# A change to a kernel

A Trainium2 kernel in Tile for eight cores. Each change is traced through the code before it is run; then its result is given, and at the end why.

## The inputs

From the reference program:

~~~python
kernel_name = 'mk_decoder_postln_d1_seqx_r8_268561'
~~~

The reference program's inputs, by name, type and shape, before any split over the cores:

~~~text
x: bfloat16 [16, 128, 256]
ctx_2048: bfloat16 [16, 128, 256]
L0_attn_Wq: bfloat16 [256, 256]
L0_attn_bq: bfloat16 [256]
L0_attn_Wk: bfloat16 [64, 256]
L0_attn_bk: bfloat16 [64]
L0_attn_Wv: bfloat16 [64, 256]
L0_attn_bv: bfloat16 [64]
L0_attn_Wo: bfloat16 [256, 256]
L0_attn_bo: bfloat16 [256]
L0_attn_q_gain: bfloat16 [16]
L0_xattn_time_decay: bfloat16 [256]
L0_xattn_time_first: bfloat16 [256]
L0_ffn_up_weight: bfloat16 [1024, 256]
L0_ffn_down_weight: bfloat16 [256, 1024]
L0_ffn_up_scale: bfloat16 [1024]
L0_ffn_down_scale: bfloat16 [256]
L0_ffn_output_scale: bfloat16 [1]
~~~

## The kernel

This version passes the check below. Lines that stand in the diff are not repeated here, as marked.

~~~python
import numpy as np
import ml_dtypes
from concourse import mybir
BF = mybir.dt.bfloat16
F32 = mybir.dt.float32
ALU = mybir.AluOpType
ACTF = mybir.ActivationFunctionType
AX = mybir.AxisListType
BIG = -1.0e30
NEG = -1.0e38
def input_shard_spec():
    s = ("core_a", "core_b", "hbm")
    return {"x": (s, None, None), "ctx_2048": (s, None, None)}
def _consts():
    bf = ml_dtypes.bfloat16
    p = np.arange(128)
    inv = 1.0 / 10000.0 ** (np.arange(0, 16, 2, dtype=np.float32) / 16)
    fr = np.outer(p.astype(np.float32), inv).astype(np.float32)
    cos, sin = np.cos(fr), np.sin(fr)
    rope = np.zeros((128, 2, 20, 16), np.float32)
    rope[:, 0, :, :8] = cos[:, None]
# ... lines 22 to 37 stand in the diff
            sel[pp * 4 + 2 * gp + 1, pp * 2 + gp, 64:128] = 1.0
# ... lines 39 to 48 stand in the diff
    out = outs[0]
    cst = {k: nc.inline_tensor(v, name="c_" + k) for k, v in _consts().items()}
    V, S, G, T = nc.vector, nc.scalar, nc.gpsimd, nc.tensor
    ld, la, lg = nc.sync.dma_start, nc.scalar.dma_start, nc.gpsimd.dma_start
# ... lines 53 to 59 stand in the diff
        wkv = cp.tile([128, 256], BF, name="wkv")
        wo = cp.tile([128, 2, 256], BF, name="wo")
        up = cp.tile([128, 8, 256], BF, name="up")
        dn = cp.tile([128, 2, 1024], BF, name="dn")
        rope = cp.tile([128, 2, 20, 16], BF, name="rope")
        sel = cp.tile([128, 12, 128], BF, name="sel")
        brow = cp.tile([128, 640], BF, name="brow")
        rows = cp.tile([4, 128], BF, name="rows")
        gain = cp.tile([128, 16], BF, name="gain")
        usb = cp.tile([128, 1024], BF, name="usb")
# ... lines 70 to 110 stand in the diff
            V.memset(va[b][:], 0.0)
            V.memset(va[b][0:64, :, 0, 16:17], 1.0)
            V.memset(va[b][64:128, :, 1, 16:17], 1.0)
            V.memset(vb[b][:, :, 16:17], 1.0)
        xT = [cp.tile([128, 2, 192], BF, name=f"xT{b}") for b in range(2)]
        wT = cp.tile([128, 2, 384], BF, name="wT")
# ... lines 117 to 134 stand in the diff
            T.matmul(pq[:, 0:384], lhsT=xT[b][:, 1, 64:192], rhs=wT[:, 1, :], start=False, stop=False)
            T.matmul(pq[:, 0:384], lhsT=ones[:], rhs=brow[:, 0:384], start=False, stop=False)
# ... lines 137 to 191 stand in the diff
            pa_ = ps.tile([128, 2, 4, 64], F32, tag="sc", name="pa_")
            for p in range(2):
                T.matmul(pa_[:, p], lhsT=qT[b][:, 0, 2 * p:2 * p + 2, :], rhs=ka[b][:], start=True, stop=True)
            V.tensor_reduce(out=nm[b][:, 0, 0:8].rearrange("p (a g) -> p a g", a=2), in_=pa_[:], axis=AX.X,
                            op=ALU.max, negate=True)
            for p in range(2):
                pb_ = ps.tile([128, 4, 128], F32, tag="sc", name="pb_")
                T.matmul(pb_[:], lhsT=qT[b][:, 1, 2 * p:2 * p + 2, :], rhs=kb[b][:], start=True, stop=True)
                V.tensor_reduce(out=nm[b][:, 1, 4 * p:4 * p + 4], in_=pb_[:], axis=AX.X, op=ALU.max, negate=True)
        def softmax_av(b):
# ... lines 202 to 208 stand in the diff
            po = ps.tile([128, 2, 2, 4, 17], F32, tag="acc", name="po")
            pst = ps.tile([128, 2, 4, 64], F32, tag="st", name="pst")
            for gp in range(2):
                T.matmul(pst[:, gp], lhsT=ka[b][:, 2 * gp:2 * gp + 2, :], rhs=qT[b][:, 0],
                         start=(gp == 0), stop=False)
            for gp in range(2):
                for p in range(2):
                    T.matmul(pst[:, gp, 2 * p:2 * p + 2, :], lhsT=sel[:, p * 2 + gp, :], rhs=mts[0][:],
# ... lines 217 to 226 stand in the diff
                    T.matmul(pst[:, i], lhsT=kb[b][:, 2 * gp + i, :], rhs=qT[b][:, 1],
                             start=(i == 0), stop=False)
                for i in range(2):
# ... lines 230 to 240 stand in the diff
            V.reciprocal(out=rec[:], in_=pov[:, :, 16])
            on = wk.tile([128, 2, 128], BF, name="on")
            V.tensor_mul(out=on[:].rearrange("q c (h d) -> q (c h) d", d=16), in0=pov[:, :, 0:16],
# ... lines 244 to 258 stand in the diff
        def prep_up():
            for t in range(2):
# ... lines 261 to 270 stand in the diff
                pt = ps.tile([128, 2, 256], BF, tag="tp", name="pt")
# ... lines 272 to 298 stand in the diff
                G.memset(wneg[:, t, 127:128], NEG)
        def prep_wo():
            wop = cp.tile([128, 2, 2, 128], BF, name="wop")
            for e in range(2):
                for a in range(2):
                    G.tensor_copy(out=wop[:, e, :, a * 64:a * 64 + 64].rearrange("p x (g d) -> p x g d", g=4),
                                  in_=wo[:, e, :].rearrange("p (g a x d) -> p a x g d", g=4, a=2, x=2)[:, a])
# ... lines 306 to 312 stand in the diff
        ab = [cp.tile([128, 2, 258], BF, name=f"ab{b}") for b in range(2)]
        for b in range(2):
            G.memset(z[b][:, 0:1], NEG)
            G.memset(ab[b][:, :, 0:2], 0.0)
        def wkv_layer(b):
# ... lines 318 to 371 stand in the diff
            for hh in range(2):
                ph = ps.tile([128, 4, 128], F32, tag=("sc", "st")[hh], name="ph")
                for i in range(4):
                    h = hh * 4 + i
# ... lines 376 to 401 stand in the diff
                incs.append(cc_.remote_dma_broadcast_einops(every[b][:], mine[b][:], remote_sem=cc_.sems[b],
                                                            repeat="R p f -> S p R f"))
            for b in range(2):
                cc_.wait_inc(cc_.sems[b], incs[b], acquire=[every[b][:]])
        for b in range(2):
            for h in range(2):
                (nc.sync, nc.scalar)[h].dma_start(
                    out=out[:].rearrange("(r b) p d -> b p r d", b=2)[b, :, 4 * h:4 * h + 4, :],
                    in_=every[b][:, 4 * h:4 * h + 4, :])
~~~

## The check

Each version is built for the chip and then run in the instruction-level simulator with its race detector on. The run must end, and the outputs must be finite and agree with the reference within bounds. A version can fail by a data race, a semaphore race, a deadlock, NaN or inf, wrong values, a read of memory that it has not written, or a refusal by the build. The simulator fills memory that was never written with NaN and refuses most reads of bytes that still belong to an earlier tile. Tile gives a tile its slot at its first write; tiles of one tag take their slots in the order in which the code first writes them, while other ready work may be reordered; a deadlock over slots is found when the kernel is built.

## Change 1, to the kernel above

~~~diff
--- before.py
+++ after.py
@@ -22,16 +22,13 @@
     rope[:, 0, :, 8:] = cos[:, None]
     rope[:, 1, :, :8] = sin[:, None]
     rope[:, 1, :, 8:] = -sin[:, None]
-    ident = np.eye(128, dtype=np.float32)
+    rope[:, :, 16:20] *= 4.0
     r = np.arange(64)
-    tail = np.zeros((128, 1088), np.float32)
-    for blk in range(8):
-        if blk < 4:
-            c = ((p[:, None] % 64) == r[None]).astype(np.float32)
-        else:
-            c = np.where((p[:, None] % 64) > r[None], BIG, 0.0)
-        tail[:, blk * 128 + 64:blk * 128 + 128] = c
-    sel = np.zeros((128, 12, 128), np.float32)
+    im = np.zeros((128, 256), np.float32)
+    im[:, 0:128] = np.eye(128)
+    im[:, 128:192] = (p[:, None] % 64) == r[None]
+    im[:, 192:256] = np.where((p[:, None] % 64) > r[None], BIG, 0.0)
+    sel = np.zeros((8, 12, 128), np.float32)
     for pp in range(2):
         for gp in range(2):
             sel[pp * 4 + 2 * gp, pp * 2 + gp, 0:64] = 1.0
@@ -39,10 +36,9 @@
         for g in range(4):
             sel[pp * 4 + g, 4 + pp * 4 + g, :] = 1.0
     return {
-        "ident": ident.astype(bf),
+        "im": im.astype(bf),
         "rope": rope.reshape(128, 640).astype(bf),
-        "tail": tail.astype(bf),
-        "sel": sel.reshape(128, 1536).astype(bf),
+        "sel": sel.reshape(8, 1536).astype(bf),
     }
 def kernel(tc, ins, outs):
     nc = tc.nc
@@ -53,7 +49,8 @@
     inp = {k: v[:] for k, v in ins.items()}
     with tc.sbuf_pool(name="cp", bufs=1) as cp, tc.sbuf_pool(name="wk", bufs=2) as wk, \
             tc.psum_pool(name="ps", bufs=2) as ps:
-        ident = cp.tile([128, 128], BF, name="ident")
+        im = cp.tile([128, 256], BF, name="im")
+        ident = im[:, 0:128]
         xt = cp.tile([128, 2, 256], BF, name="xt")
         ct = cp.tile([128, 2, 256], BF, name="ct")
         wq = cp.tile([128, 2, 256], BF, name="wq")
@@ -70,41 +67,40 @@
         dsb = cp.tile([128, 256], BF, name="dsb")
         osb = cp.tile([128, 1], BF, name="osb")
         tk = [cp.tile([128, 1088], BF, name=f"tk{b}") for b in range(2)]
-        G.memset(brow[:], 0.0)
+        V.memset(brow[:], 0.0)
         ld(out=xt[:], in_=inp["x"].rearrange("b p d -> p b d"))
         la(out=wq[:], in_=inp["L0_attn_Wq"].rearrange("(t p) d -> p t d", p=128))
-        ld(out=ident[:], in_=cst["ident"][:])
+        ld(out=im[:], in_=cst["im"][:])
         la(out=wkv[0:64, :], in_=inp["L0_attn_Wk"])
         ld(out=wkv[64:128, :], in_=inp["L0_attn_Wv"])
+        S.preload_act_table_set("natural_log_exp_and_others")
         lg(out=brow[0:1, 0:256], in_=inp["L0_attn_bq"].unsqueeze(0))
         lg(out=brow[0:1, 256:320], in_=inp["L0_attn_bk"].unsqueeze(0))
         lg(out=brow[0:1, 320:384], in_=inp["L0_attn_bv"].unsqueeze(0))
+        lg(out=gain[:], in_=inp["L0_attn_q_gain"].partition_broadcast(128))
         ld(out=rope[:].rearrange("p a h d -> p (a h d)"), in_=cst["rope"][:])
-        ld(out=gain[:], in_=inp["L0_attn_q_gain"].partition_broadcast(128))
-        for b in range(2):
-            ld(out=tk[b][:], in_=cst["tail"][:])
-        ld(out=sel[:].rearrange("p a k -> p (a k)"), in_=cst["sel"][:])
         ld(out=up[:], in_=inp["L0_ffn_up_weight"].rearrange("(t p) d -> p t d", p=128))
-        lg(out=brow[0:1, 384:640], in_=inp["L0_attn_bo"].unsqueeze(0))
+        ld(out=usb[:], in_=inp["L0_ffn_up_scale"].partition_broadcast(128))
         ld(out=wo[:], in_=inp["L0_attn_Wo"].rearrange("(t p) d -> p t d", p=128))
         ld(out=dn[:], in_=inp["L0_ffn_down_weight"].rearrange("(t p) d -> p t d", p=128))
         ld(out=ct[:], in_=inp["ctx_2048"].rearrange("b p d -> p b d"))
-        ld(out=rows[0:2, :], in_=inp["L0_xattn_time_decay"].rearrange("(a p) -> a p", p=128))
-        ld(out=rows[2:4, :], in_=inp["L0_xattn_time_first"].rearrange("(a p) -> a p", p=128))
-        ld(out=usb[:], in_=inp["L0_ffn_up_scale"].partition_broadcast(128))
         ld(out=dsb[:], in_=inp["L0_ffn_down_scale"].partition_broadcast(128))
-        ld(out=osb[:], in_=inp["L0_ffn_output_scale"].partition_broadcast(128))
+        lg(out=osb[:], in_=inp["L0_ffn_output_scale"].partition_broadcast(128))
         ones = cp.tile([128, 128], BF, name="ones")
         V.memset(ones[:], 1.0)
-        mhalf = cp.tile([128, 1], F32, name="mhalf")
-        V.memset(mhalf[:], -0.5)
-        epsq = cp.tile([128, 1], F32, name="epsq")
-        V.memset(epsq[:], 1.1920929e-07)
+        eps = cp.tile([128, 2], F32, name="eps")
+        V.memset(eps[:, 0:1], 16 * 1.1920929e-07)
+        V.memset(eps[:, 1:2], 1e-5)
         nm = [cp.tile([128, 2, 128], BF, name=f"nm{b}") for b in range(2)]
         ka = [cp.tile([128, 4, 64], BF, name=f"ka{b}") for b in range(2)]
         kb = [cp.tile([128, 4, 128], BF, name=f"kb{b}") for b in range(2)]
         va = [cp.tile([128, 2, 2, 17], BF, name=f"va{b}") for b in range(2)]
         vb = [cp.tile([128, 4, 17], BF, name=f"vb{b}") for b in range(2)]
+        V.memset(sel[:], 0.0)
+        lg(out=sel[0:8].rearrange("p a k -> p (a k)"), in_=cst["sel"][:])
+        lg(out=brow[0:1, 384:640], in_=inp["L0_attn_bo"].unsqueeze(0))
+        lg(out=rows[0:2, :], in_=inp["L0_xattn_time_decay"].rearrange("(a p) -> a p", p=128))
+        lg(out=rows[2:4, :], in_=inp["L0_xattn_time_first"].rearrange("(a p) -> a p", p=128))
         for b in range(2):
             V.memset(nm[b][:], 0.0)
             V.memset(kb[b][64:128, :, 0:64], 0.0)
@@ -117,18 +113,21 @@
         for b in range(2):
             pt = ps.tile([128, 2, 128], BF, tag="tp", name="pt")
             for t in range(2):
-                T.transpose(pt[:, t, :], xt[:, b, t * 128:(t + 1) * 128], ident[:])
+                T.transpose(pt[:, t, :], xt[:, b, t * 128:(t + 1) * 128], ident)
             V.tensor_copy(out=xT[b][:, :, 64:192], in_=pt[:])
             V.tensor_copy(out=xT[b][:, :, 0:64], in_=pt[:, :, 0:64])
         for t in range(2):
             pt = ps.tile([128, 384], BF, tag=("sc", "st")[t], name="pt")
             for e in range(2):
-                T.transpose(pt[:, e * 128:(e + 1) * 128], wq[:, e, t * 128:(t + 1) * 128], ident[:])
-            T.transpose(pt[:, 256:384], wkv[:, t * 128:(t + 1) * 128], ident[:])
+                T.transpose(pt[:, e * 128:(e + 1) * 128], wq[:, e, t * 128:(t + 1) * 128], ident)
+            T.transpose(pt[:, 256:384], wkv[:, t * 128:(t + 1) * 128], ident)
             S.copy(out=wT[:, t, :], in_=pt[:])
+        for b in range(2):
+            for c in range(2):
+                V.tensor_copy(out=tk[b][:, c * 512:c * 512 + 512].rearrange("p (j x) -> p j x", x=128)[:, :, 64:128],
+                              in_=im[:, 128 + c * 64:192 + c * 64].unsqueeze(1).to_broadcast([128, 4, 64]))
         qkb = [cp.tile([128, 20, 16], BF, name=f"qkb{b}") for b in range(2)]
-        rr = cp.tile([128, 2, 20], F32, name="rr")
-        ss = cp.tile([128, 2, 20], F32, name="ss")
+        pqs = []
         for b in range(2):
             pq = ps.tile([128, 448], F32, tag="acc", name="pq")
             T.matmul(pq[:, 0:384], lhsT=xT[b][:, 0, 64:192], rhs=wT[:, 0, :], start=True, stop=False)
@@ -137,55 +136,64 @@
             for t in range(2):
                 T.matmul(pq[:, 384:448], lhsT=xT[b][:, t, 0:128], rhs=wT[:, t, 320:384], start=False, stop=False)
             T.matmul(pq[:, 384:448], lhsT=ones[:], rhs=brow[:, 320:384], start=False, stop=True)
+            pqs.append(pq)
+        def head_norm(b):
+            pq = pqs[b]
+            V.tensor_copy(out=qkb[b][:].rearrange("p h d -> p (h d)"), in_=pq[:, 0:320])
             sq = wk.tile([128, 320], F32, name="sq")
+            ss = wk.tile([128, 20], F32, name="ss")
+            rr = wk.tile([128, 20], F32, name="rr")
             S.activation(out=sq[:], in_=pq[:, 0:320], func=ACTF.Square)
-            V.tensor_copy(out=qkb[b][:].rearrange("p h d -> p (h d)"), in_=pq[:, 0:320])
-            V.tensor_reduce(out=ss[:, b, :], in_=sq[:].rearrange("p (h d) -> p h d", d=16), axis=AX.X, op=ALU.add)
+            V.tensor_reduce(out=ss[:], in_=sq[:].rearrange("p (h d) -> p h d", d=16), axis=AX.X, op=ALU.add)
+            t1 = wk.tile([128, 20, 16], BF, name="t1")
+            t2 = wk.tile([128, 20, 16], BF, name="t2")
+            G.tensor_mul(out=t2[:, :, 0:8], in0=qkb[b][:, :, 8:16], in1=rope[:, 1, :, 0:8])
+            G.tensor_mul(out=t2[:, :, 8:16], in0=qkb[b][:, :, 0:8], in1=rope[:, 1, :, 8:16])
+            V.tensor_mul(out=t1[:], in0=qkb[b][:], in1=rope[:, 0])
+            S.activation(out=rr[:], in_=ss[:], func=ACTF.Ln, bias=eps[:, 0:1])
+            S.activation(out=rr[:], in_=rr[:], func=ACTF.Exp, scale=-0.5)
             S.copy(out=vb[b][:, :, 0:16], in_=pq[:, 320:384].rearrange("p (g d) -> p g d", d=16))
             for i in range(2):
                 S.copy(out=va[b][i * 64:(i + 1) * 64, :, i, 0:16],
                        in_=pq[i * 64:(i + 1) * 64, 384:448].rearrange("p (a i d) -> p a i d", i=2, d=16)[:, :, i, :])
-        S.activation(out=rr[:], in_=ss[:], func=ACTF.Sqrt, bias=epsq[:], scale=1.0 / 16)
-        V.reciprocal(out=rr[:], in_=rr[:])
-        for b in range(2):
-            V.scalar_tensor_tensor(out=rr[:, b, 0:16], in0=rr[:, b, 0:16], scalar=0.25, in1=gain[:],
-                                   op0=ALU.mult, op1=ALU.mult)
-        for b in range(2):
-            t1 = wk.tile([128, 20, 16], BF, name="t1")
-            t2 = wk.tile([128, 20, 16], BF, name="t2")
-            V.tensor_mul(out=t1[:], in0=qkb[b][:], in1=rope[:, 0])
-            G.tensor_mul(out=t2[:, :, 0:8], in0=qkb[b][:, :, 8:16], in1=rope[:, 1, :, 0:8])
-            G.tensor_mul(out=t2[:, :, 8:16], in0=qkb[b][:, :, 0:8], in1=rope[:, 1, :, 8:16])
+            yield
+            V.tensor_mul(out=rr[:, 0:16], in0=rr[:, 0:16], in1=gain[:])
             V.tensor_add(out=t1[:], in0=t1[:], in1=t2[:])
             V.tensor_mul(
                 out=tk[b][:, 0:512].rearrange("p (j x) -> p j x", j=4)[:, :, 0:64]
                     .rearrange("p j (g d) -> p g j d", g=4),
                 in0=t1[:, 0:16, :].rearrange("p (g j) d -> p g j d", g=4),
-                in1=rr[:, b, 0:16].rearrange("p (g j) -> p g j", g=4).unsqueeze(3).to_broadcast([128, 4, 4, 16]))
+                in1=rr[:, 0:16].rearrange("p (g j) -> p g j", g=4).unsqueeze(3).to_broadcast([128, 4, 4, 16]))
             V.tensor_mul(
                 out=tk[b][:, 512:1088].rearrange("p (g x) -> p g x", x=144)[:, :, 0:16],
                 in0=t1[:, 16:20, :],
-                in1=rr[:, b, 16:20].unsqueeze(2).to_broadcast([128, 4, 16]))
+                in1=rr[:, 16:20].unsqueeze(2).to_broadcast([128, 4, 16]))
+            yield
         qT = [cp.tile([128, 2, 4, 64], BF, name=f"qT{b}") for b in range(2)]
-        for b in range(2):
+        def qk_transpose(b):
             pt = ps.tile([128, 8, 128], BF, tag="tp", name="pt")
             for blk in range(8):
-                T.transpose(pt[:, blk, :], tk[b][:, blk * 128:(blk + 1) * 128], ident[:])
+                T.transpose(pt[:, blk, :], tk[b][:, blk * 128:(blk + 1) * 128], ident)
             S.copy(out=qT[b][:].rearrange("p c j q -> p j c q"), in_=pt[:, 0:4, :].rearrange("p j (c q) -> p j c q", c=2))
             V.tensor_copy(out=ka[b][:], in_=pt[:, 4:8, 0:64])
             V.tensor_copy(out=kb[b][:, :, 64:128], in_=pt[:, 4:8, 64:128])
-            S.copy(out=kb[b][0:64, :, 0:64], in_=pt[0:64, 4:8, 0:64])
-        def layernorm(src, dst):
+            G.tensor_copy(out=kb[b][0:64, :, 0:64], in_=ka[b][0:64, :, :])
+        def layernorm(src, dst, act):
             st = wk.tile([128, 6], F32, tag="st6", name="st")
             mv = wk.tile([128, 2], F32, tag="mv", name="mv")
-            rs = wk.tile([128, 2], F32, tag="rs", name="rs")
+            rs = wk.tile([128, 3], F32, tag="rs", name="rs")
             V.bn_stats(out=st[:], in_=src)
             V.bn_aggr(out=mv[:], in_=st[:])
-            V.tensor_scalar_add(out=rs[:, 0:1], in0=mv[:, 1:2], scalar1=1e-5)
-            G.tensor_tensor(out=rs[:, 0:1], in0=rs[:, 0:1], in1=mhalf[:], op=ALU.pow)
-            G.tensor_scalar(out=rs[:, 1:2], in0=mv[:, 0:1], scalar1=rs[:, 0:1], scalar2=-1.0,
-                            op0=ALU.mult, op1=ALU.mult)
-            S.activation(out=dst, in_=src, func=ACTF.Identity, scale=rs[:, 0:1], bias=rs[:, 1:2])
+            S.activation(out=rs[:, 0:1], in_=mv[:, 1:2], func=ACTF.Ln, bias=eps[:, 1:2])
+            S.activation(out=rs[:, 0:1], in_=rs[:, 0:1], func=ACTF.Exp, scale=-0.5)
+            yield
+            if act:
+                V.tensor_scalar_mul(out=rs[:, 1:2], in0=mv[:, 0:1], scalar1=-1.0)
+                S.activation(out=rs[:, 2:3], in_=rs[:, 1:2], func=ACTF.Identity, scale=rs[:, 0:1])
+                S.activation(out=dst, in_=src, func=ACTF.Identity, scale=rs[:, 0:1], bias=rs[:, 2:3])
+            else:
+                V.tensor_scalar(out=dst, in0=src, scalar1=mv[:, 0:1], scalar2=rs[:, 0:1],
+                                op0=ALU.subtract, op1=ALU.mult)
         x1 = [cp.tile([128, 256], BF, name=f"x1{b}") for b in range(2)]
         woT = cp.tile([128, 2, 256], BF, name="woT")
         def scores(b):
@@ -202,7 +210,7 @@
             mts = []
             for h in range(2):
                 pm = ps.tile([128, 128], BF, tag="tp", name="pm")
-                T.transpose(pm[:], nm[b][:, h, :], ident[:])
+                T.transpose(pm[:], nm[b][:, h, :], ident)
                 mt = wk.tile([128, 128], BF, tag=f"mt{h}", name="mt")
                 V.tensor_copy(out=mt[:], in_=pm[:])
                 mts.append(mt)
@@ -217,10 +225,7 @@
                              start=False, stop=(gp == 1 and p == 1))
             pe = wk.tile([128, 2, 4, 64], BF, tag="pea", name="pe")
             S.activation(out=pe[:], in_=pst[:], func=ACTF.Exp)
-            for gp in range(2):
-                for p in range(2):
-                    T.matmul(po[:, 0, p, 2 * gp:2 * gp + 2, :], lhsT=pe[:, gp, 2 * p:2 * p + 2, :],
-                             rhs=va[b][:, gp], start=True, stop=True)
+            pes = []
             for gp in range(2):
                 pst = ps.tile([128, 2, 4, 64], F32, tag="st", name="pst")
                 for i in range(2):
@@ -230,11 +235,18 @@
                     for p in range(2):
                         T.matmul(pst[:, i, 2 * p:2 * p + 2, :], lhsT=sel[:, 4 + p * 4 + 2 * gp + i, :], rhs=mts[1][:],
                                  start=False, stop=(i == 1 and p == 1))
-                pe = wk.tile([128, 2, 4, 64], BF, tag="peb", name="pe")
-                S.activation(out=pe[:], in_=pst[:], func=ACTF.Exp)
+                pb = wk.tile([128, 2, 4, 64], BF, tag=f"peb{gp}", name="pb")
+                S.activation(out=pb[:], in_=pst[:], func=ACTF.Exp)
+                pes.append(pb)
+            yield
+            for gp in range(2):
+                for p in range(2):
+                    T.matmul(po[:, 0, p, 2 * gp:2 * gp + 2, :], lhsT=pe[:, gp, 2 * p:2 * p + 2, :],
+                             rhs=va[b][:, gp], start=True, stop=True)
+            for gp in range(2):
                 for i in range(2):
                     for p in range(2):
-                        T.matmul(po[:, 1, p, 2 * gp + i, :], lhsT=pe[:, i, 2 * p:2 * p + 2, :],
+                        T.matmul(po[:, 1, p, 2 * gp + i, :], lhsT=pes[gp][:, i, 2 * p:2 * p + 2, :],
                                  rhs=vb[b][:, 2 * gp + i, :], start=True, stop=True)
             pov = po[:].rearrange("q c p g d -> q (c p g) d")
             rec = wk.tile([128, 16], F32, name="rec")
@@ -244,15 +256,17 @@
                          in1=rec[:].unsqueeze(2).to_broadcast([128, 16, 16]))
             pt = ps.tile([128, 2, 128], BF, tag="tp", name="pt")
             for c in range(2):
-                T.transpose(pt[:, :, c * 64:(c + 1) * 64], on[:, c, :], ident[:])
+                T.transpose(pt[:, :, c * 64:(c + 1) * 64], on[:, c, :], ident)
             oT = wk.tile([128, 2, 128], BF, name="oT")
             S.copy(out=oT[:], in_=pt[:])
             pa = ps.tile([128, 256], F32, tag="acc", name="pa")
-            T.matmul(pa[:], lhsT=ident[:], rhs=xt[:, b, :], start=True, stop=False)
+            T.matmul(pa[:], lhsT=ident, rhs=xt[:, b, :], start=True, stop=False)
             T.matmul(pa[:], lhsT=ones[:], rhs=brow[:, 384:640], start=False, stop=False)
             T.matmul(pa[:], lhsT=oT[:, 0, :], rhs=woT[:, 0, :], start=False, stop=False)
             T.matmul(pa[:], lhsT=oT[:, 1, :], rhs=woT[:, 1, :], start=False, stop=True)
-            layernorm(pa[:], x1[b][:])
+            yield
+            yield from layernorm(pa[:], x1[b][:], False)
+            yield
         upT = cp.tile([128, 2, 8, 128], BF, name="upT")
         dnT = cp.tile([128, 8, 256], BF, name="dnT")
         dsc = cp.tile([128, 256], BF, name="dsc")
@@ -261,10 +275,11 @@
                 for hh in range(2):
                     pt = ps.tile([128, 4, 128], BF, tag="tp", name="pt")
                     for i in range(4):
-                        T.transpose(pt[:, i, :], up[:, hh * 4 + i, t * 128:(t + 1) * 128], ident[:])
+                        T.transpose(pt[:, i, :], up[:, hh * 4 + i, t * 128:(t + 1) * 128], ident)
                     sl = upT[:, t, hh * 4:hh * 4 + 4, :]
                     S.activation(out=sl, in_=pt[:], func=ACTF.Sign)
                     G.tensor_mul(out=sl, in0=sl, in1=usb[:, hh * 512:hh * 512 + 512].rearrange("p (a b) -> p a b", a=4))
+                    yield
         def prep_dn():
             G.tensor_mul(out=dsc[:], in0=dsb[:], in1=osb[:].to_broadcast([128, 256]))
             for hh in range(4):
@@ -272,27 +287,29 @@
                 for i in range(2):
                     for t in range(2):
                         h = hh * 2 + i
-                        T.transpose(pt[:, i, t * 128:(t + 1) * 128], dn[:, t, h * 128:(h + 1) * 128], ident[:])
+                        T.transpose(pt[:, i, t * 128:(t + 1) * 128], dn[:, t, h * 128:(h + 1) * 128], ident)
                 sl = dnT[:, hh * 2:hh * 2 + 2, :]
                 S.activation(out=sl, in_=pt[:], func=ACTF.Sign)
                 G.tensor_mul(out=sl, in0=sl, in1=dsc[:].unsqueeze(1).to_broadcast([128, 2, 256]))
+                yield
         ctT = [cp.tile([128, 2, 128], BF, name=f"ctT{b}") for b in range(2)]
         cols = cp.tile([128, 4], F32, name="cols")
         edec = cp.tile([128, 2], F32, name="edec")
         ccp = cp.tile([128, 2], F32, name="ccp")
         wneg = cp.tile([128, 2, 128], F32, name="wneg")
-        def prep_wkv():
+        G.memset(wneg[:], 0.0)
+        def prep_ct():
             for b in range(2):
                 pt = ps.tile([128, 2, 128], BF, tag="tp", name="pt")
                 for t in range(2):
-                    T.transpose(pt[:, t, :], ct[:, b, t * 128:(t + 1) * 128], ident[:])
+                    T.transpose(pt[:, t, :], ct[:, b, t * 128:(t + 1) * 128], ident)
                 S.copy(out=ctT[b][:], in_=pt[:])
+        def prep_decay():
             pt = ps.tile([128, 4], BF, tag="tp", name="pt")
             T.transpose(pt[:], rows[:], ident[0:4, 0:4])
             S.copy(out=cols[:], in_=pt[:])
             S.activation(out=edec[:], in_=cols[:, 0:2], func=ACTF.Exp)
             G.tensor_sub(out=ccp[:], in0=edec[:], in1=cols[:, 2:4])
-            G.memset(wneg[:], 0.0)
             for t in range(2):
                 G.tensor_scalar(out=wneg[:, t, :], in0=wneg[:, t, :], scalar1=edec[:, t:t + 1], scalar2=-1.0,
                                 op0=ALU.add, op1=ALU.mult)
@@ -306,7 +323,7 @@
             for jj in range(2):
                 pt = ps.tile([128, 256], BF, tag="tp", name="pt")
                 for e in range(2):
-                    T.transpose(pt[:, e * 128:(e + 1) * 128], wop[:, e, jj, :], ident[:])
+                    T.transpose(pt[:, e * 128:(e + 1) * 128], wop[:, e, jj, :], ident)
                 S.copy(out=woT[:, jj, :], in_=pt[:])
         x2 = [cp.tile([128, 256], BF, name=f"x2{b}") for b in range(2)]
         z = [cp.tile([128, 257], F32, name=f"z{b}") for b in range(2)]
@@ -318,54 +335,62 @@
             vT = ctT[b][:].rearrange("p t s -> p (t s)")
             pt = ps.tile([128, 256], BF, tag="tp", name="pt")
             for t in range(2):
-                T.transpose(pt[:, t * 128:(t + 1) * 128], x1[b][:, t * 128:(t + 1) * 128], ident[:])
+                T.transpose(pt[:, t * 128:(t + 1) * 128], x1[b][:, t * 128:(t + 1) * 128], ident)
             V.tensor_tensor_scan(out=z[b][:, 1:257], data0=pt[:], data1=wneg[:].rearrange("p t s -> p (t s)"),
                                  initial=NEG, op0=ALU.max, op1=ALU.add)
             d1 = wk.tile([128, 256], F32, name="d1")
             V.tensor_sub(out=d1[:], in0=z[b][:, 0:256], in1=pt[:])
             m1 = wk.tile([128, 2, 256], F32, name="m1")
             m2 = wk.tile([128, 2, 256], F32, name="m2")
+            for t in range(2):
+                sl = slice(t * 128, (t + 1) * 128)
+                G.tensor_scalar(out=m2[:, 0, sl], in0=d1[:, sl], scalar1=ccp[:, t:t + 1], scalar2=0.0,
+                                op0=ALU.add, op1=ALU.min)
+                G.tensor_scalar(out=m2[:, 1, sl], in0=d1[:, sl], scalar1=ccp[:, t:t + 1], scalar2=0.0,
+                                op0=ALU.add, op1=ALU.max)
             V.tensor_scalar_min(out=m1[:, 0, :], in0=d1[:], scalar1=0.0)
             V.tensor_scalar(out=m1[:, 1, :], in0=d1[:], scalar1=0.0, scalar2=-1.0, op0=ALU.max, op1=ALU.mult)
             ex = wk.tile([128, 2, 256], BF, name="ex")
             ey = wk.tile([128, 2, 256], BF, name="ey")
             S.activation(out=ex[:], in_=m1[:], func=ACTF.Exp)
-            for t in range(2):
-                sl = slice(t * 128, (t + 1) * 128)
-                V.tensor_scalar(out=m2[:, 0, sl], in0=d1[:, sl], scalar1=ccp[:, t:t + 1], scalar2=0.0,
-                                op0=ALU.add, op1=ALU.min)
-                V.tensor_scalar(out=m2[:, 1, sl], in0=d1[:, sl], scalar1=ccp[:, t:t + 1], scalar2=0.0,
-                                op0=ALU.add, op1=ALU.max)
+            yield
+            ev = wk.tile([128, 256], BF, name="ev")
+            V.tensor_tensor_scan(out=ab[b][:, 0, 2:258], data0=ex[:, 0, :], data1=ex[:, 1, :], initial=0.0,
+                                 op0=ALU.mult, op1=ALU.add)
+            V.tensor_mul(out=ev[:], in0=ex[:, 1, :], in1=vT)
             S.activation(out=ey[:, 0, :], in_=m2[:, 0, :], func=ACTF.Exp)
             S.activation(out=ey[:, 1, :], in_=m2[:, 1, :], func=ACTF.Exp, scale=-1.0)
-            ev = wk.tile([128, 256], BF, name="ev")
-            V.tensor_mul(out=ev[:], in0=ex[:, 1, :], in1=vT)
-            V.tensor_tensor_scan(out=ab[b][:, 0, 2:258], data0=ex[:, 0, :], data1=ex[:, 1, :], initial=0.0,
-                                 op0=ALU.mult, op1=ALU.add)
+            yield
             V.tensor_tensor_scan(out=ab[b][:, 1, 2:258], data0=ex[:, 0, :], data1=ev[:], initial=0.0,
                                  op0=ALU.mult, op1=ALU.add)
+            nd = wk.tile([128, 2, 256], BF, name="nd")
+            rc = wk.tile([128, 256], F32, name="rc")
+            rb = wk.tile([128, 256], BF, name="rb")
+            V.tensor_mul(out=nd[:, 0, :], in0=ab[b][:, 0, 1:257], in1=ey[:, 0, :])
+            V.tensor_add(out=nd[:, 0, :], in0=nd[:, 0, :], in1=ey[:, 1, :])
+            S.activation(out=rc[:], in_=nd[:, 0, :], func=ACTF.Ln)
+            S.activation(out=rb[:], in_=rc[:], func=ACTF.Exp, scale=-1.0)
             ew = wk.tile([128, 256], BF, name="ew")
             V.tensor_mul(out=ew[:], in0=ey[:, 1, :], in1=vT)
-            nd = wk.tile([128, 2, 256], BF, name="nd")
-            V.tensor_mul(out=nd[:], in0=ab[b][:, :, 1:257], in1=ey[:, 0, :].unsqueeze(1).to_broadcast([128, 2, 256]))
-            V.tensor_add(out=nd[:, 0, :], in0=nd[:, 0, :], in1=ey[:, 1, :])
+            V.tensor_mul(out=nd[:, 1, :], in0=ab[b][:, 1, 1:257], in1=ey[:, 0, :])
             V.tensor_add(out=nd[:, 1, :], in0=nd[:, 1, :], in1=ew[:])
-            rc = wk.tile([128, 256], F32, name="rc")
-            V.reciprocal(out=rc[:], in_=nd[:, 0, :])
+            yield
             y = wk.tile([128, 256], BF, name="y")
-            V.tensor_mul(out=y[:], in0=nd[:, 1, :], in1=rc[:])
+            V.tensor_mul(out=y[:], in0=nd[:, 1, :], in1=rb[:])
             pa = ps.tile([128, 256], F32, tag="acc", name="pa")
-            T.matmul(pa[:], lhsT=ident[:], rhs=x1[b][:], start=True, stop=False)
-            for t in range(2):
-                T.matmul(pa[:, t * 128:(t + 1) * 128], lhsT=y[:, t * 128:(t + 1) * 128], rhs=ident[:],
+            T.matmul(pa[:], lhsT=ident, rhs=x1[b][:], start=True, stop=False)
+            for t in range(2):
+                T.matmul(pa[:, t * 128:(t + 1) * 128], lhsT=y[:, t * 128:(t + 1) * 128], rhs=ident,
                          start=False, stop=(t == 1))
-            layernorm(pa[:], x2[b][:])
+            yield
+            yield from layernorm(pa[:], x2[b][:], False)
+            yield
         mine = [cp.tile([128, 256], BF, name=f"mine{b}") for b in range(2)]
         every = [cp.tile([128, 8, 256], BF, name=f"every{b}") for b in range(2)]
         def ffn_layer(b):
             pt = ps.tile([128, 2, 128], BF, tag="tp", name="pt")
             for t in range(2):
-                T.transpose(pt[:, t, :], x2[b][:, t * 128:(t + 1) * 128], ident[:])
+                T.transpose(pt[:, t, :], x2[b][:, t * 128:(t + 1) * 128], ident)
             xT2 = wk.tile([128, 2, 128], BF, name="xT2")
             V.tensor_copy(out=xT2[:], in_=pt[:])
             hd = wk.tile([128, 8, 128], BF, name="hd")
@@ -376,26 +401,69 @@
                     T.matmul(ph[:, i, :], lhsT=upT[:, 0, h, :], rhs=xT2[:, 0, :], start=True, stop=False)
                     T.matmul(ph[:, i, :], lhsT=upT[:, 1, h, :], rhs=xT2[:, 1, :], start=False, stop=True)
                 if hh == 0:
-                    V.tensor_scalar_max(out=hd[:, 0:4, :], in0=ph[:], scalar1=0.0)
+                    S.activation(out=hd[:, 0:4, :], in_=ph[:], func=ACTF.Relu)
                 else:
-                    S.activation(out=hd[:, 4:8, :], in_=ph[:], func=ACTF.Relu)
+                    V.tensor_scalar_max(out=hd[:, 4:8, :], in0=ph[:], scalar1=0.0)
+            yield
             pa = ps.tile([128, 256], F32, tag="acc", name="pa")
-            T.matmul(pa[:], lhsT=ident[:], rhs=x2[b][:], start=True, stop=False)
+            T.matmul(pa[:], lhsT=ident, rhs=x2[b][:], start=True, stop=False)
             for h in range(8):
                 T.matmul(pa[:], lhsT=hd[:, h, :], rhs=dnT[:, h, :], start=False, stop=(h == 7))
-            layernorm(pa[:], mine[b][:])
+            yield
+            yield from layernorm(pa[:], mine[b][:], False)
+            yield
+        def step(g, n=1):
+            for _ in range(n):
+                next(g, None)
+        hn = [head_norm(b) for b in range(2)]
+        sa = [softmax_av(b) for b in range(2)]
+        wl = [wkv_layer(b) for b in range(2)]
+        fl = [ffn_layer(b) for b in range(2)]
+        pu, pd = prep_up(), prep_dn()
+        step(hn[0])
+        step(hn[1])
+        step(pu, 2)
+        step(hn[0])
+        qk_transpose(0)
+        step(hn[1])
         scores(0)
+        qk_transpose(1)
+        step(pu, 2)
         prep_wo()
-        softmax_av(0)
-        prep_up()
+        prep_decay()
+        step(sa[0])
         scores(1)
-        prep_wkv()
-        softmax_av(1)
-        wkv_layer(0)
-        prep_dn()
-        wkv_layer(1)
-        ffn_layer(0)
-        ffn_layer(1)
+        step(pd, 1)
+        step(sa[0])
+        step(sa[1])
+        step(sa[0])
+        step(sa[0], 1)
+        prep_ct()
+        step(sa[1])
+        step(wl[0])
+        step(sa[1])
+        step(wl[0])
+        step(sa[1])
+        step(wl[0])
+        step(pd, 1)
+        step(wl[0])
+        step(wl[1])
+        step(wl[0])
+        step(pd, 2)
+        step(wl[1])
+        step(wl[0])
+        step(wl[1])
+        step(wl[0])
+        step(fl[0])
+        step(wl[1])
+        step(fl[0])
+        step(wl[1])
+        step(fl[0])
+        step(wl[1], 5)
+        step(fl[0], 5)
+        step(fl[1], 9)
+        for g in hn + sa + wl + fl + [pu, pd]:
+            assert next(g, None) is None
         with tc.collective(replica_groups=[list(range(8))], shared_outs=[every[0][:], every[1][:]], sems=2) as cc_:
             incs = []
             for b in range(2):
~~~

### Trace

1. Hunks in order.
- Constants: `ident` and `tail` give way to `im` [128,256] (identity, 64-column identity, mask). `sel` shrinks to 8 rows. The K heads of rope are scaled by 4.
- Tiles: `im` replaces `ident`, which becomes an access pattern.
- Loads: the `tk` and `ident` loads go. `brow` memset moves to Vector. `sel` gets a memset plus an 8-row load. `eps` [128,2] replaces `mhalf` and `epsq`.
- Transposes take `ident`. Column-slice copies fill parts of `tk`.
- `head_norm`, `softmax_av`, `layernorm`, `wkv_layer`, `ffn_layer`, `prep_up`, `prep_dn` become generators. Inverse roots use Ln and Exp.
- `kb` upper block is copied from `ka` by GpSimd. `prep_wkv` splits into `prep_ct` and `prep_decay`.
- The wkv reciprocal becomes Ln/Exp. A hand-made step schedule ends the hunks.

2. Generator counts. `head_norm` has 2 yields and gets 2 steps. `prep_up` has 4 and gets 2+2. `prep_dn` has 4 and gets 1+1+2. `softmax_av` yields after the exps, after `pa`, inside `layernorm`, and at the end: 4. `sa[0]` gets 4 and `sa[1]` gets 4. `wkv_layer` has 6 yields; `wl[0]` gets 7 steps, `wl[1]` gets 5 and then 5 more. `ffn_layer` has 4; `fl[0]` gets 3+5, `fl[1]` gets 9. The assertion `next(g, None) is None` always holds, since a bare yield also gives None, but no body code is left unrun.

3. Is each product written before its reader? `woT` comes from `prep_wo()` before the second step of `sa[0]`. `x1[0]` is written in the fourth step of `sa[0]`, before the first step of `wl[0]`. `x1[1]` is written in the fourth step of `sa[1]`, before the first step of `wl[1]`. `wneg` and `ccp` come from `prep_decay()`, with `G.memset(wneg[:], 0.0)` traced earlier. `ctT` comes from `prep_ct()`. `x2[0]` is written in step 6 of `wl[0]`, before `step(fl[0])`. `dnT` is complete before `fl[0]` step 2. All present.

4. Can the `acc` slots (2) deadlock? Order of first writes: pq0, pq1, po0, pa0, po1, pa1, wl0 pa, wl1 pa, fl0 pa, fl1 pa. Both pq tiles are last read in the first `head_norm` steps. po0 and pa0 live together, and pa0 ends in the fourth step of `sa[0]`, before po1. pa1 ends before wl0's pa. wl0's pa ends at its step 6, before wl1's pa at step 4. At fl0's pa only wl1's pa is live. Never more than two. `tp`, `sc` and `st` tiles are consumed in the step that writes them. No cycle.

5. Work-pool slots of two: `t1`, `t2` and `rr` are live for b=0 and b=1 between the two `head_norm` steps, exactly two. `peb0`, `peb1` and `pea` have one tile per b. The wkv temporaries have one per b. These fit.

6. Norm arithmetic. `rr` = exp(-0.5·ln(ss + 16·eps)) = 0.25/sqrt(ss/16 + eps). Q heads formerly got the factor 0.25 explicitly, so they agree. K heads need factor 1, and `rope[:, :, 16:20] *= 4.0` supplies 4 on both the cos and sin parts. It matches.

7. `sel`: `V.memset(sel[:], 0.0)` covers all 128 partitions, and the load then writes partitions 0 to 7. The nonzero rows are pp*4+g, at most 7, so the whole contraction is defined. The overlap of memset and DMA is ordered by Tile, since both are tracked writes to one tile. `brow` is treated the same way. GpSimd reads only SBUF in the new `kb` copy: `in_=ka[b][0:64, :, :]` is SBUF, and the Trainium skill's PSUM page bars that engine only from PSUM.

8. `tk`, a buffer whose full-width load was removed. Before, `ld(out=tk[b][:], in_=cst["tail"][:])` wrote all 1088 columns, with zeros in columns blk*128 to blk*128+63. Who writes those now? The writers in the new code:
 - the c=0 copy, into `tk[b][:, 0:512]` viewed as (j x), x=128, `[:, :, 64:128]`: columns 64-127, 192-255, 320-383, 448-511;
 - the c=1 copy: columns 576-639, 704-767, 832-895, 960-1023;
 - the Q product in `head_norm`: `[:, :, 0:64]` of four blocks: 0-63, 128-191, 256-319, 384-447;
 - the K product: `tk[b][:, 512:1088]` viewed with x=144, `[:, :, 0:16]`: g=0 gives 512-527, g=1 gives 656-671, g=2 gives 800-815, g=3 gives 944-959.

9. Coverage of blocks 4 to 7. Block 4 spans 512-639: written are 512-527 and 576-639, so 528-575 is not. Block 5 spans 640-767: written are 656-671 and 704-767, so 640-655 and 672-703 are not. Block 6: 768-799 and 816-831 are not. Block 7 spans 896-1023: 896-943 is not. Each block leaves 48 columns without a writer.

10. Does a memset close it? The tile is declared as `tk = [cp.tile([128, 1088], BF, ...)]`, and the next line is `V.memset(brow[:], 0.0)`. The setup loop clears `nm`, part of `kb`, `va` and sets `vb`. From there through `wT`, the transposes, the copies, `pq` and `head_norm`, all lines are printed, and none clears `tk`. The pool has bufs=1 and `tk` has its own names, so the bytes hold no earlier tile's zeros.

11. The read. `qk_transpose(0)` runs `for blk in range(8)` with `T.transpose(pt[:, blk, :], tk[b][:, blk * 128:(blk + 1) * 128], ident)`. Blocks 0-3 are complete. Block 4 reads columns 512-639, including 528-575, never written. In the simulator those are NaN. As a matmul against identity the transpose would carry them into partitions 16-63 of `pt[:, 4]`, then into `ka` and `kb`, and the score matmuls would contract over them against `qT`, giving NaN in every score.

12. Remaining places. `im[:, 128:192]` and `im[:, 192:256]` give the identity and mask blocks the old tail held. `nd[:, 0, :]` is a sum of positive exponentials, so Ln is defined. `eps` is written in both columns before use. The `rs` chain writes each column before reading it. No further fault.

13. Weighing. The schedule, the slots and the arithmetic close. The unwritten 48 columns in each of blocks 4-7 are read on every schedule, at the first `qk_transpose`, before any output exists. The forecast is a failure by reading memory that was never written. The NaN on the way is the consequence of the same read, and the second-best label.

Verdict before the run: it reads memory that it has not written, or goes out of bounds (chance of passing: 3 in 100).

### Result

The version produced NaN or inf.

~~~text
concourse.bass_interp.WorkerFailure: Worker process crashed during simulation: 1 (exit code 1), 2 (exit code 1), 3 (exit code 1), 4 (exit code 1), 5 (exit code 1), 6 (exit code 1), 7 (exit code 1), 8 (exit code 1)
Worker 1 raised bass_rust.NonfiniteError: pt_294 has 12288 nan elements, 37.5%
(The other workers' errors are in this exception's `raised`, and on stderr.)
~~~

## Trying a fix

Steps 9 to 11 found this fault. The copies of `pt[:, 4:8, 0:64]` and `pt[:, 4:8, 64:128]` each read 128 x 256 = 32768 elements; partitions 16 to 63 give 48 x 256 = 12288 NaN, 37.5%. Columns 512 to 1023 need zeros before the partial writers.

~~~diff
--- before.py
+++ after.py
@@ -104,4 +104,5 @@
         for b in range(2):
             V.memset(nm[b][:], 0.0)
+            V.memset(tk[b][:, 512:1024], 0.0)
             V.memset(kb[b][64:128, :, 0:64], 0.0)
             V.memset(va[b][:], 0.0)
~~~

The memset precedes the `im` copies and the K product in program order, and Tile orders the overlapping writes. Every column of blocks 4 to 7 is then defined, with the zeros that the removed `tail` supplied; columns from 1024 on are never read. It adds no tile and no slot. The remaining risk is a fault later in the hand-made schedule or in the Ln and Exp arithmetic, which this NaN hid; both close when recounted. Chance of passing: 90 in 100.

The patched version passed the check.

The run confirms that the write to columns 512 to 1023 of `tk` removes the NaN, and that the rest of the change passes the check; the patched version was not run on a chip. The count of 12288 in the try holds, but only block 4 has its NaN in partitions 16 to 63: block 4+g has NaN in the 48 of partitions 0 to 63 that are not 16g to 16g+15, and four blocks of 48 x 64 give 12288. The patch cures the fault: the zeros that `tail` supplied exist again. The memset also covers the columns that the c=1 copies and the K product then overwrite, so these writers must come after it. Nothing else of the change is given up.

## Why change 1 failed

The check states the deciding rule: memory that was never written is filled with NaN; here the transposes carried that NaN into `pt`, and the read of `pt` that met it failed. Before the change, `ld(out=tk[b][:], in_=cst["tail"][:])` wrote every column of `tk`, so the columns between the partial writers held zeros.

On a chip (not run) harm follows too: the score matmuls contract `ka` over all 128 partitions with `qT`, whose partitions 0-63 hold the Q values of all four groups. Leftover bytes multiply real queries, so scores are wrong unless those bytes happen to be zero.

The trace in hindsight. The cause was found in steps 8 to 11. The last step put the unwritten read first and called NaN its consequence; the run surfaced that NaN instead, in a `pt` tile, before any score. The patched version passed with one added line.

Step 4 holds, though its order needs care. The first `step(sa[1])` comes before the third step of `sa[0]` and calls `ps.tile` for `po1`, but the matmuls that write `po` stand after the first `yield`. `po1` is therefore first written in the second step of `sa[1]`, after the fourth step of `sa[0]` has read `pa0`, and a slot is given at the first write.

To carry over. When a full-width constant load is replaced by partial copies, list the written column ranges of each block and subtract them from what the transposes read; the zeros the old constant supplied need a writer too.
